# A change to a kernel

A Trainium2 kernel in raw Bass. Each change is traced through the code before it is run; then its result is given, and at the end why.

## The inputs

The reference program's inputs, by name, type and shape:

~~~text
x: float32 [6250, 256]
src: int32 [100000]
dst: int32 [100000]
edge_type_8: int32 [100000]
L0_gnn_W1: float32 [256, 128]
L0_gnn_b1: float32 [128]
L0_gnn_W2: float32 [128, 256]
L0_gnn_b2: float32 [256]
L0_ffn_router_w: float32 [8, 256]
L0_ffn_w1: float32 [8, 256, 256]
L0_ffn_b1: float32 [8, 256]
L0_ffn_w2: float32 [8, 256, 256]
L0_ffn_b2: float32 [8, 256]
L1_gnn_W: float32 [8, 256, 256]
L1_gnn_attn_src: float32 [8, 32]
L1_gnn_attn_dst: float32 [8, 32]
L1_ffn_Wr: float32 [256, 8]
L1_ffn_br: float32 [8]
L1_ffn_W1: float32 [8, 256, 512]
L1_ffn_b1: float32 [8, 512]
L1_ffn_W2: float32 [8, 512, 256]
L1_ffn_b2: float32 [8, 256]
L1_ffn_gamma: float32 [256]
L1_ffn_beta: float32 [256]
~~~

## The kernel

This version passes the check below. Parts that the changes do not touch are left out, as marked.

~~~python
from contextlib import ExitStack
import concourse.bass as bass
from concourse import mybir
ALU = mybir.AluOpType
ACT = mybir.ActivationFunctionType
F32 = mybir.dt.float32
BF16 = mybir.dt.bfloat16
I32 = mybir.dt.int32
AX = mybir.AxisListType.X
P = 128
NODES = 6250
D = 256
KD = D // P
HID = 128
EDGES = 100000
TYPES = 8
HEADS = 8
HD = D // HEADS
EXPERTS = 8
FF = 512
NT = -(-NODES // P)
NPAD = NT * P
ET = -(-EDGES // P)
STEPS = -(-(ET + NT - 1) // 16) * 16
ETP = ET + 2
SCH = -(-(STEPS + 8) // P)
PSTEPS = SCH * P
# ... lines 28 to 33 left out
ROW = D + HEADS
GT = 7
NG = NT // GT
GH = GT * P // 2
HW = HD + 1
SBS = 16
NSB = STEPS // SBS
RB = 3
LINK = P + 1
# ... lines 43 to 49 left out
        self.sem = ctx.enter_context(nc.semaphore(name))
        self.base = 0
    def lift(self, engine):
        engine.sem_inc(self.sem, 1)
        self.base = 1
    def after(self, n):
        self.base += n
class Tally:
    def __init__(self, engine, counts, start=0):
        self.engine, self.sem, self.start, self.base, self.n = engine, counts.sem, start, counts.base, 0
    def up(self):
        self.n += 1
        return 1
    def value(self):
        return self.base + self.start + self.n
def load_registers(engine, name, row, start, count, top=None):
    regs = [engine.alloc_register(f"{name}_{engine.engine.name}_{q}") for q in range(count)]
    engine.load(regs, row[0:1, bass.ds(start, count)])
    return regs if top is None else [engine.snap(r, min_val=0, max_val=top) for r in regs]
# ... lines 69 to 88 left out
def gnn_ffn_kernel(nc, x, src, dst, typ, src_e, dst_first, dst_firsts, g_w1, g_b1, g_w2, g_b2, m_rw, m_w1, m_b1,
# ... lines 90 to 92 left out
    def sb(name, shape, dt=F32, where=ctx):
        return where.enter_context(nc.sbuf_tensor(name, shape, dt))
    def sig(name):
        return Count(ctx, nc, name)
    with ctx:
        t_gcn = [nc.dram_tensor(f"t_gcn{k}", (NPAD, HID), F32, kind="Internal").ap() for k in range(2)]
        t_msg = nc.dram_tensor("t_msg", (NPAD * TYPES, ROW), F32, kind="Internal").ap()
        t_same = nc.dram_tensor("t_same", (PSTEPS, LINK), F32, kind="Internal").ap()
        t_same8 = nc.dram_tensor("t_same8", (PSTEPS // SBS, SBS, HEADS, LINK), F32, kind="Internal").ap()
        t_near = nc.dram_tensor("t_near", (PSTEPS // SBS, SBS * P), BF16, kind="Internal").ap()
# ... lines 103 to 109 left out
        big = sb("big", [P, NT * ROW])
# ... lines 111 to 115 left out
        through = sb("through", [1, PSTEPS])
# ... lines 117 to 119 left out
        iota = sb("iota", [P, P])
        ident = sb("ident", [P, P])
        iota8m = sb("iota8m", [P, 8])
        ones = sb("ones", [1, P])
        minus_p = sb("minus_p", [P, 1])
        dinv = sb("dinv", [P, NT])
# ... lines 126 to 131 left out
        ps = [psum[:, b, :] for b in range(8)]
        s_in = sig("s_in")
        s_out = sig("s_out")
        s_pool = sig("s_pool")
        s_dve = sig("s_dve")
        s_act = sig("s_act")
        s_pe = sig("s_pe")
        s_row = [sig(f"s_row{j}") for j in range(RB * SBS)]
        s_stage = sig("s_stage")
        s_used = sig("s_used")
        s_clear = sig("s_clear")
        s_hot = sig("s_hot")
        s_added = sig("s_added")
        s_ld = [sig(f"s_ld{j}") for j in range(4)]
        s_same = sig("s_same")
        s_a, s_b, s_c, s_d, s_e, s_f = (sig(f"s_{k}") for k in "abcdef")
        with nc.Block() as b:
            @b.vector
            def _(v):
                for s in (s_pool, s_dve, s_act, s_pe, s_stage, s_used, s_clear, s_hot, s_added, s_a, s_b, s_c, s_d, s_e, s_f):
                    s.lift(v)
        gcn_rows = ctx.enter_context(ExitStack())
        idx1 = sb("idx1", [P, ETP], I32, gcn_rows)
# ... lines 155 to 158 left out
        w1 = sb("w1", [P, KD, HID], F32, gcn_rows)
        b1 = sb("b1", [P, HID], F32, gcn_rows)
        b2 = sb("b2", [P, D], F32, gcn_rows)
        firsts_i = sb("firsts_i", [P, -(-ETP // P)], I32, gcn_rows)
        def build_hot(v, buf, start, ramp, n=8):
            return v.tensor_tensor(buf, dloc[:, bass.ds(start, n)].unsqueeze(2).to_broadcast([P, n, P]),
                                   ramp.unsqueeze(1).to_broadcast([P, n, P]), ALU.is_equal)
        with ExitStack() as ph:
            acc = big[:, 0:NT * HID].rearrange("p (n f) -> p n f", f=HID)
            wide_acc = big[:, 0:(NT + GROUP - 1) * HID].rearrange("p (n f) -> p n f", f=HID)
# ... lines 169 to 177 stand in the diff
            s_rows = s_row[SCH:SCH + NG]
# ... lines 179 to 186 stand in the diff
                step_i = sb("step_i", [P, SCH], I32, dg)
                nid_i = sb("nid_i", [P, NT], I32, dg)
                pcol = sb("pcol", [P, 1], F32, dg)
                stepf = sb("stepf", [P, SCH], F32, dg)
                krow = sb("krow", [1, ETP], F32, dg)
                kall = dloc[:, 0:ETP]
                tf = sb("tf", [P, SCH], F32, dg)
                ti = sb("ti", [P, SCH], I32, dg)
                nf = sb("nf", [P, SCH], F32, dg)
                n128 = sb("n128", [P, SCH], F32, dg)
                raw = [[sb(f"raw{k}_{c}", [P, P], I32, dg) for c in range(SCH)] for k in range(3)]
                rowf = [[sb(f"rowf{k}_{c}", [P, P], F32, dg) for c in range(2)] for k in range(6)]
# ... lines 199 to 234 stand in the diff
                    sp.wait_ge(s_same.sem, s_same.base + 32)
# ... lines 236 to 245 stand in the diff
                        g.wait_ge(s_tile.sem, s_tile.base + 2 * p + 2)
                        for n in range(p * GT, (p + 1) * GT):
# ... lines 248 to 278 stand in the diff
                        v.wait_ge(s_row[k].sem, s_row[k].base + 48)
                        if k >= 2:
                            v.wait_ge(s_act.sem, s_act.base + k - 1)
                        r, q = [raw[m][k][:] for m in range(3)], [rowf[m][k % 2][:] for m in range(6)]
                        v.tensor_scalar(q[0], r[0], n128[:, k:k + 1], None, ALU.add).then_inc(c.sem, c.up())
                        v.tensor_copy(q[1], r[0]).then_inc(c.sem, c.up())
                        v.tensor_copy(q[2], r[2]).then_inc(c.sem, c.up())
                        v.wait_ge(c.sem, c.value())
                        v.tensor_scalar(q[4], q[0], 0.0, None, ALU.is_ge).then_inc(c.sem, c.up())
                        v.wait_ge(c.sem, c.value())
                        v.scalar_tensor_tensor(q[4], q[0], float(P - 1), q[4], ALU.is_le, ALU.mult).then_inc(c.sem, c.up())
                        v.wait_ge(c.sem, c.value())
                        v.scalar_tensor_tensor(q[5], q[1], 1.0, q[4], ALU.add, ALU.mult).then_inc(c.sem, c.up())
                        v.wait_ge(c.sem, c.value())
                        v.scalar_tensor_tensor(near[:, k, :], q[0], 1.0, q[4], ALU.add, ALU.mult).then_inc(c.sem, c.up())
                        v.tensor_tensor(same[:, k, 1:P], q[5][:, 1:P], q[5][:, 0:P - 1], ALU.is_equal).then_inc(c.sem, c.up())
                        v.scalar_tensor_tensor(q[3], r[1], float(TYPES), r[2], ALU.mult, ALU.add).then_inc(c.sem, c.up())
                        v.wait_ge(c.sem, c.value())
# ... lines 297 to 360 stand in the diff
                    v.tensor_tensor(lntmp[:], me, mo, ALU.subtract).then_inc(c.sem, c.up())
                    v.tensor_tensor(rstd[:], ve, vo, ALU.add).then_inc(c.sem, c.up())
                    v.wait_ge(c.sem, c.value())
                    v.tensor_scalar(mean[:], mean[:], 0.5, None, ALU.mult).then_inc(c.sem, c.up())
# ... lines 365 to 367 left out
                    v.wait_ge(c.sem, c.value())
                    v.tensor_scalar(rstd[:], rstd[:], 1.0 / D, EPS, ALU.mult, ALU.add).then_inc(s_norm.sem, 1)
                    v.wait_ge(s_norm.sem, s_norm.base + 2)
# ... lines 371 to 405 stand in the diff
                        "p (h s) -> p h s", s=8)[:, :, 0]).then_inc(c.sem, c.up())
                    v.memset(big[:, NT * HID:(NT + GROUP - 1) * HID], 0.0).then_inc(c.sem, c.up())
                    v.wait_ge(s_act.sem, s_act.base + SCH)
                    v.tensor_scalar(past[:], slot[:], 911.0, None, ALU.mult).then_inc(c.sem, c.up())
                    v.tensor_scalar(fetch[:], slot[:].rearrange("p (q s) -> p q s", s=GROUP)[:, :, GROUP - 1], 3, None,
                                    ALU.arith_shift_right).then_inc(c.sem, c.up())
                    by_group = nrow[:].rearrange("p (q s) -> p q s", s=GROUP)
                    v.wait_ge(c.sem, c.value())
                    v.tensor_scalar(past[:], past[:], 16, None, ALU.arith_shift_right).then_inc(c.sem, c.up())
                    v.wait_ge(c.sem, c.value())
                    v.scalar_tensor_tensor(slot[:], past[:], -float(RING), slot[:], ALU.mult, ALU.add).then_inc(c.sem, c.up())
                    v.wait_ge(c.sem, c.value())
                    v.tensor_tensor(past[:].rearrange("p (q s) -> p q s", s=GROUP), by_group,
                                    by_group[:, :, 0:1].to_broadcast([1, PSTEPS // GROUP, GROUP]), ALU.subtract).then_inc(c.sem, c.up())
                    v.wait_ge(c.sem, c.value())
# ... lines 421 to 437 stand in the diff
                            t.wait_ge(s_act.sem, s_act.base + k)
                        for m in range(2):
                            t.transpose(ps[2][:, m * P:(m + 1) * P], rowf[2 * m][k % 2][:], ident[:])
                            t.transpose(ps[2][0:1, (m + 2) * P:(m + 3) * P], rowf[5][k % 2][:, m * (P - 1):m * (P - 1) + 1], ident[:])
                        t.transpose(ps[3][:, 0:P], rowf[3][k % 2][:], ident[:])
                        t.transpose(ps[3][0:1, 2 * P:3 * P], tf[:, k:k + 1], ident[:])
                        t.transpose(ps[3][0:1, P:2 * P], nf[:, k:k + 1], ident[:]).then_inc(s_pe.sem, 1)
# ... lines 445 to 451 left out
                    def project(n):
                        t.wait_ge(s_added.sem, s_added.base + n + 1)
                        if n >= 3:
                            t.wait_ge(s_e.sem, s_e.base + n - 2)
                        for k in range(KD):
                            m = t.matmul(ps[4 + n % 3][:, 0:HID], xnt[n % 4][:, k * P:(k + 1) * P], w1[:, k, :],
# ... lines 458 to 481 stand in the diff
                        a.wait_ge(s_pe.sem, s_pe.base + k + 2)
                        w = slice(k * P, (k + 1) * P)
                        for m, o in enumerate((dloc, typf)):
                            a.copy(o[:, w], ps[2][:, m * P:(m + 1) * P]).then_inc(s_b.sem, 1)
                        for m, o in enumerate((onward, through)):
                            a.copy(o[:, w], ps[2][0:1, (m + 2) * P:(m + 3) * P]).then_inc(s_b.sem, 1)
                        a.copy(slot[:, w], ps[3][0:1, 2 * P:3 * P]).then_inc(s_b.sem, 1)
                        a.copy(idx3[:, w], ps[3][:, 0:P]).then_inc(s_b.sem, 1)
# ... lines 490 to 495 stand in the diff
                        if n < NT:
                            a.wait_ge(s_hot.sem, s_hot.base + n + 1)
                            if n >= 4:
                                a.wait_ge(s_f.sem, s_f.base + n - 3)
# ... lines 500 to 519 stand in the diff
            s_act.after(SCH)
            s_b.after(7 * SCH)
# ... lines 522 to 535 stand in the diff
                with nc.Block() as b, ExitStack() as cv:
                    ring = sb(f"ring{conv}", [P, RING, HID], F32, cv)
                    def sums(q):
                        bank = 2 * (q % 2)
                        return psum[:, bank:bank + 2, :].rearrange("p b (r f) -> p (b r) f", f=HID)
                    @b.gpsimd
                    def _(g):
                        freed_to = g.alloc_register(f"freed{conv}")
                        freed_at = g.alloc_register(f"freed_at{conv}")
                        for p in range(HALVES):
# ... lines 546 to 550 left out
                            for j in range(min(8, ET - 8 * p)):
                                g.indirect_dma_start(out=ring[:, p % HALF_RING * 8 + j, :], out_offset=None, in_=t_gcn[conv],
                                                     in_offset=bass.IndirectOffsetOnAxis(ap=idx1[:, p * 8 + j:p * 8 + j + 1], axis=0)
                                                     ).then_inc(s_row[p % HALF_RING].sem, 16)
                    @b.sync
                    def _(sp):
                        for p in range(HALVES):
                            sp.wait_ge(s_row[p % HALF_RING].sem, s_row[p % HALF_RING].base + 128 * (p // HALF_RING) + 16 * min(8, ET - 8 * p))
                            sp.sem_inc(s_c.sem, 1)
                    def ended_by(q):
                        return 0 if q < HALVES else min(GROUP * q + GROUP - ETP + 1, NT)
                    @b.scalar
                    def _(a):
                        rows_of = t_gcn[1].rearrange("(n p) f -> p n f", p=P)
                        def store(q):
                            n = slice(ended_by(q - 1), ended_by(q))
# ... lines 567 to 650 left out
        with ExitStack() as mo:
# ... lines 652 to 657 left out
            with ExitStack() as ex:
# ... lines 659 to 664 left out
                with ExitStack() as ph:
# ... lines 666 to 698 left out
                    vector_steps = []
# ... lines 700 to 974 left out
                with ExitStack() as ph:
# ... lines 976 to 991 left out
                    vector_steps = []
# ... lines 993 to 995 left out
                    with nc.Block() as b:
# ... lines 997 to 1029 left out
                            def up(i):
                                batch(t, up_of, 1, i)
                                t.wait_ge(s_flat.sem, s_flat.base + i + 1)
                                if i >= 2:
                                    t.wait_ge(s_biased.sem, s_biased.base + i - 1)
                                e = t.snap(up_of[i % 8], min_val=0, max_val=EXPERTS - 1)
                                for k in range(KD):
                                    m = t.matmul(ps[2 + i % 2][:, 0:D], xt[i % 3][:, k * P:(k + 1) * P], w1[:, e, k, :],
                                                 start=(k == 0), stop=(k == KD - 1))
                                m.then_inc(s_up.sem, 1)
# ... lines 1040 to 1082 left out
                        def _(v):
# ... lines 1084 to 1086 left out
                            def bias(i):
# ... lines 1088 to 1155 left out
            with ExitStack() as ph:
# ... lines 1157 to 1162 left out
                rows = [sb(f"a_rows{k}", [P, TYPES, HEADS, HW], F32, ph) for k in range(2)]
                s_comb, s_eps, s_seen, s_spread, s_inv, s_norm = (sig(f"s_p_{k}") for k in ("comb", "eps", "seen", "spread", "inv", "norm"))
                s_turned, s_flat, s_wide, s_left, s_right, s_attn = (
# ... lines 1166 to 1290 left out
            acc = big[:].rearrange("p (n w) -> p n w", w=ROW)
            with ExitStack() as ph:
                ring = xs_ring[:].rearrange("p (s h c) -> p s h c", h=HEADS, c=HW)
                hot = [sb(f"a_hot{k}", [P, SBS, P], F32, ph) for k in range(2)]
                near = [sb(f"a_near{k}", [P, SBS * P], BF16, ph) for k in range(2)]
# ... lines 1296 to 1351 left out
                with nc.Block() as b:
# ... lines 1353 to 1363 left out
                    def _(sp):
# ... lines 1365 to 1368 left out
                        def nodes(n):
# ... lines 1370 to 1384 left out
                    def _(a):
# ... lines 1386 to 1403 left out
                        def tables(n):
                            if n >= 2:
                                a.wait_ge(s_chain.sem, chain(n - 2, "behind"))
                            at = slice(n * SBS, (n + 1) * SBS)
                            a.copy(thru[n % 2][:, :, 1:SBS + 1],
                                   through[:, at].unsqueeze(1).to_broadcast([1, HEADS, SBS])).then_inc(s_linked.sem, 1)
                            a.copy(onw[n % 2][:, :, 1:SBS + 1], onward[:, at].unsqueeze(1).to_broadcast([1, HEADS, SBS])).then_inc(s_linked.sem, 1)
                        for k in range(-1, NSB + 1):
# ... lines 1412 to 1415 left out
                                a.wait_ge(s_cross.sem, cross(k, "sum"))
# ... lines 1417 to 1423 left out
                                a.wait_ge(s_cross.sem, cross(k, "rows"))
# ... lines 1425 to 1430 left out
                            if 0 <= k < NSB:
                                a.wait_ge(s_chain.sem, chain(k, "fall"))
                                a.activation(fade[:], fade[:], ACT.Exp,
                                             scale=joined[0:1, k * SBS:k * SBS + 1]).then_inc(s_fade.sem, 1)
# ... lines 1435 to 1516 left out
                    def _(v):
# ... lines 1518 to 1543 left out
                                v.wait_ge(s_cross.sem, cross(n - 2, "sum"))
# ... lines 1545 to 1584 left out
                        def weigh(q):
                            n, h = divmod(q, 2)
                            v.wait_ge(s_soft.sem, s_soft.base + 2 * n + 1)
                            rows = ring[:, slots(n, h), :, 0:HD]
# ... lines 1589 to 1651 left out
        with ExitStack() as ph:
# ... lines 1653 to 1672 left out
            LAST = NODES - (NT - 1) * P
            s_div, s_res, s_var, s_root, s_ready, s_xn, s_turn, s_flat = (
                sig(f"s_t_{k}") for k in ("div", "res", "var", "root", "ready", "xn", "turn", "flat"))
            vector_steps = []
            with ExitStack() as nz, nc.Block() as b:
# ... lines 1678 to 1743 left out
                def _(a):
# ... lines 1745 to 1747 left out
                    def normalise(n):
# ... lines 1749 to 1751 left out
                        a.activation(xn[n % 4][:], xs[:, n, :], ACT.Identity, bias=shift[:, n:n + 1],
                                     scale=rstd[:, n:n + 1]).then_inc(s_xn.sem, 1)
# ... lines 1754 to 1766 left out
                def _(t):
# ... lines 1768 to 1774 left out
                    def feature_sums(n):
                        rows = P if n < NT - 1 else LAST
# ... lines 1777 to 1787 left out
            vector_steps = []
# ... lines 1789 to 1877 left out
            with nc.Block() as b:
# ... lines 1879 to 1898 left out
                def _(a):
                    with a.Fori(0, NG) as i:
                        for e in range(2):
                            for u in range(UE):
# ... lines 1903 to 1906 left out
                                a.activation(hid[0][:, f, q * GH:(q + 1) * GH], ps[u % 4][:, 0:GH], ACT.Gelu,
                                             bias=b1[e][:, f:f + 1]).then_inc(s_act.sem, 1)
# ... lines 1909 to 1971 left out
def kernel(x, src, dst, edge_type_8, L0_gnn_W1, L0_gnn_b1, L0_gnn_W2, L0_gnn_b2, L0_ffn_router_w,
# ... lines 1973 to 1991 left out
        "src_e": tiles(src, 0).T,
# ... lines 1993 to 2010 left out
    for name, a in arrays.items():
        a = np.ascontiguousarray(a)
        feeds[f"in_{name}"] = a
        args.append(nc.dram_tensor(f"in_{name}", a.shape, mybir.dt.from_np(a.dtype), kind="ExternalInput").ap())
# ... lines 2015 to 2018 left out
~~~

## The check

Each version is built for the chip and then run in the instruction-level simulator with its race detector on. The run must end, and the outputs must be finite and agree with the reference within bounds. A version can fail by a data race, a semaphore race, a deadlock, NaN or inf, wrong values, a read of memory that it has not written, or a refusal by the build. The simulator fills memory that was never written with NaN and refuses most reads of bytes that still belong to an earlier tile.

## Change 1, to the kernel above

~~~diff
--- before.py
+++ after.py
@@ -169,9 +169,10 @@
             hot_at = (NT + GROUP - 1) * HID
             hot = [big[:, hot_at + k * 8 * P:hot_at + (k + 1) * 8 * P].rearrange("p (s e) -> p s e", e=P) for k in range(2)]
             xn, xnt = ([big[:, hot_at + k * D:hot_at + (k + 1) * D] for k in range(m, m + 4)] for m in (0, 4))
-            kcmp = big[:, hot_at:hot_at + SCH * ETP].rearrange("p (c e) -> p c e", e=ETP)
+            kcmp = big[:, hot_at + 8 * D:hot_at + 8 * D + 4 * ETP].rearrange("p (c e) -> p c e", e=ETP)
             GW = GT * P
             FT = -(-ETP // P)
+            prev = big[:, hot_at + 8 * D + 4 * ETP:hot_at + 8 * D + 4 * ETP + 2 * P].rearrange("p (k e) -> p k e", e=P)
             tile_i = past[:, 0:ETP]
             first_i = nrow[:, 0:ETP]
             nodes_i = idx3[:, 0:GW]
@@ -179,8 +180,18 @@
             s_counted, s_tile, s_norm, s_deg, s_wide = s_row[37:42]
             s_got = [s_ld[1]] + s_row[42:48]
             vector_steps = []
-            EARLY = 3
-            late = {3 + GT * (p - EARLY): p for p in range(EARLY, NG)}
+            s_begun = s_row[14]
+            EARLY = 5
+            EARLY_COUNTS = {0: 1, 2: 2, 5: 3}
+            LATE_AT = EARLY * FT - 1
+            SCALED = 5
+            TABLES = {30 + 3 * k: k for k in range(SCH)}
+            LASTS = {max(0, 6 * p - 5): p for p in range(NG)}
+            SCALES = {36 + 2 * g: g for g in range(SCALED)}
+            def on_vector(p, f):
+                return p == 0 and f % 2 == 0
+            def begun_by(i, vector):
+                return sum(on_vector(k // FT, k % FT) == vector for k in range(i + 1))
             with ExitStack() as dg, nc.Block() as b:
                 iota_i = sb("iota_i", [P, P], I32, dg)
                 pcol_i = sb("pcol_i", [P, 1], I32, dg)
@@ -199,36 +210,41 @@
                 same = sb("same", [P, SCH, LINK], F32, dg)
                 near = sb("near", [P, SCH, P], BF16, dg)
                 deg = sb("deg", [P, NT], F32, dg)
-                first = sb("first", [P, FT], F32, dg)
+                first = sb("first", [P, NG, FT], F32, dg)
                 nodes_f = sb("nodes", [P, GW], F32, dg)
                 nodes = nodes_f[:]
                 nid = sb("nid", [P, NT], F32, dg)
                 began = [sb(f"began{k}", [P, GW], BF16, dg) for k in range(4)]
+                found = sb("found", [P, GT, P], BF16, dg)
                 ones_b = sb("ones_b", [P, 1], BF16, dg)
+                halves_b = sb("halves_b", [P, 1], BF16, dg)
                 zeros_b = sb("zeros_b", [1, P], BF16, dg)
                 tile_of = sb("tile_of", [P, NT], I32, dg)
                 rows = sb("rows", [P, NT, P], I32, dg)
                 below = sb("below", [P, 2, NT + 1], F32, dg)
-                prev = sb("prev", [P, 2, P], F32, dg)
                 @b.sync
                 def _(sp):
+                    sp.dma_start(firsts_i[:], dst_firsts).then_inc(s_ld[3].sem, 16)
                     sp.dma_start(first_i, dst_first).then_inc(s_ld[2].sem, 16)
-                    sp.dma_start(firsts_i[:], dst_firsts).then_inc(s_ld[3].sem, 16)
                     xr = x.rearrange("(n p) f -> p n f", p=P)
                     for g in range(NG):
                         sp.dma_start(xs[:, g * GT:(g + 1) * GT, :], xr[:, g * GT:(g + 1) * GT, :]).then_inc(s_got[g].sem, 16)
-                    sp.dma_start(idx1[:], src_e).then_inc(s_ld[0].sem, 16)
                     sp.dma_start(w1[:], g_w1.rearrange("(k p) f -> p k f", p=P)).then_inc(s_in.sem, 16)
                     sp.dma_start(gw2[:], g_w2).then_inc(s_in.sem, 16)
                     sp.dma_start(b1[:], g_b1.to_broadcast([P, HID])).then_inc(s_in.sem, 16)
                     sp.dma_start(b2[:], g_b2.to_broadcast([P, D])).then_inc(s_in.sem, 16)
-                    sp.wait_ge(s_d.sem, s_d.base + SCH)
-                    sp.dma_start(t_same.rearrange("(c p) e -> p c e", p=P), same[:]).then_inc(s_same.sem, 16)
-                    sp.dma_start(t_near.rearrange("b (j e) -> (b j) e", e=P).rearrange("(c p) e -> p c e", p=P), near[:]).then_inc(s_same.sem, 16)
+                    sp.dma_start(idx1[:], src_e).then_inc(s_ld[0].sem, 16)
                     rows_of = t_gcn[0].rearrange("(n p) f -> p n f", p=P)
                     for g in range(NG):
                         n = slice(g * GT, (g + 1) * GT)
-                        sp.wait_ge(s_wide.sem, s_wide.base + g + 1)
+                        if g == NG - 1:
+                            sp.wait_ge(s_d.sem, s_d.base + SCH)
+                            sp.dma_start(t_same.rearrange("(c p) e -> p c e", p=P), same[:]).then_inc(s_same.sem, 16)
+                            sp.dma_start(t_near.rearrange("b (j e) -> (b j) e", e=P).rearrange("(c p) e -> p c e", p=P), near[:]).then_inc(s_same.sem, 16)
+                        if g < SCALED:
+                            sp.wait_ge(s_wide.sem, s_wide.base + g + 1)
+                        else:
+                            sp.wait_ge(s_e.sem, s_e.base + (g + 1) * GT)
                         sp.dma_start(rows_of[:, n, :], acc[:, n, :]).then_inc(s_out.sem, 16)
                     sp.wait_ge(s_ld[0].sem, s_ld[0].base + 16)
                     sp.wait_ge(s_in.sem, s_in.base + 64)
@@ -236,10 +252,10 @@
                     sp.wait_ge(s_out.sem, s_out.base + 16 * NG)
                 @b.gpsimd
                 def _(g):
+                    g.iota(nodes_i, [[1, GW]], base=0, channel_multiplier=0).then_inc(s_pool.sem, 1)
+                    g.iota(tile_i, [[1, ETP]], base=0, channel_multiplier=0).then_inc(s_pool.sem, 1)
                     g.iota(iota_i[:], [[1, P]], base=0, channel_multiplier=0).then_inc(s_pool.sem, 1)
                     g.iota(pcol_i[:], [[0, 1]], base=0, channel_multiplier=1).then_inc(s_pool.sem, 1)
-                    g.iota(nodes_i, [[1, GW]], base=0, channel_multiplier=0).then_inc(s_pool.sem, 1)
-                    g.iota(tile_i, [[1, ETP]], base=0, channel_multiplier=0).then_inc(s_pool.sem, 1)
                     g.iota(step_i[:], [[P, SCH]], base=0, channel_multiplier=1).then_inc(s_pool.sem, 1)
                     g.iota(nid_i[:], [[P, NT]], base=0, channel_multiplier=1).then_inc(s_pool.sem, 1)
                     def last_rows(p):
@@ -248,31 +264,30 @@
                             g.indirect_dma_start(out=rows[:, n, :], out_offset=None, in_=dst,
                                                  in_offset=bass.IndirectOffsetOnAxis(ap=tile_of[:, n:n + 1], axis=0)
                                                  ).then_inc(s_rows[p].sem, 16)
-                    last_rows(0)
+                    for p in range(NG):
+                        last_rows(p)
                     g.wait_ge(s_c.sem, s_c.base + 4)
                     for c in range(SCH):
                         for k, a in enumerate((dst, src, typ)):
                             g.indirect_dma_start(out=raw[k][c][:], out_offset=None, in_=a,
                                                  in_offset=bass.IndirectOffsetOnAxis(ap=ti[:, c:c + 1], axis=0)
                                                  ).then_inc(s_row[c].sem, 16)
-                    for p in range(1, NG):
-                        last_rows(p)
                 @b.vector
                 def _(v):
                     c = Tally(v, s_dve)
                     def begin(p):
+                        v.wait_ge(s_stage.sem, s_stage.base + p + 1)
                         for f in range(FT):
                             i = p * FT + f
-                            if i >= 4:
-                                v.wait_ge(s_counted.sem, s_counted.base + i - 3)
-                            v.tensor_scalar(began[i % 4][:], nodes, first[:, f:f + 1], None, ALU.is_ge).then_inc(s_a.sem, 1)
-                        v.wait_ge(s_a.sem, s_a.base + p * FT + FT)
-                        v.tensor_scalar(first[:], first[:], -float(GW), None, ALU.add).then_inc(s_stage.sem, 1)
-                        v.wait_ge(s_stage.sem, s_stage.base + p + 2)
+                            if on_vector(p, f):
+                                if i >= 4:
+                                    v.wait_ge(s_counted.sem, s_counted.base + i - 3)
+                                v.tensor_scalar(began[i % 4][:], nodes, first[:, p, f:f + 1], None, ALU.is_ge).then_inc(s_a.sem, 1)
                     def count(p):
                         w = slice(p * GT + 1, p * GT + 1 + GT)
                         v.wait_ge(s_counted.sem, s_counted.base + p * FT + FT)
-                        v.tensor_scalar(below[:, 0, w], ps[7][:, 0:GT], -1.0, 0.0, ALU.add, ALU.max).then_inc(s_tile.sem, 1)
+                        by_act = sum(not on_vector(p, f) for f in range(FT))
+                        v.tensor_scalar(below[:, 0, w], ps[7][:, 0:GT], by_act * P / 2 - 1.0, 0.0, ALU.add, ALU.max).then_inc(s_tile.sem, 1)
                         v.wait_ge(s_tile.sem, s_tile.base + 2 * p + 1)
                         v.tensor_copy(tile_of[:, p * GT:(p + 1) * GT], below[:, 0, w]).then_inc(s_tile.sem, 1)
                     def tables(k):
@@ -297,64 +312,71 @@
                         v.sem_inc(s_d.sem, 1)
                     def last_ones(p):
                         w = slice(p * GT, (p + 1) * GT)
-                        found = began[p % 4][:].rearrange("p (n e) -> p n e", e=P)
+                        hit = found[:]
                         v.wait_ge(s_rows[p].sem, s_rows[p].base + 16 * GT)
-                        v.tensor_tensor(found, rows[:, w, :], nid[:, w].unsqueeze(2).to_broadcast([P, GT, P]), ALU.is_le).then_inc(c.sem, c.up())
-                        v.wait_ge(c.sem, c.value())
-                        v.tensor_reduce(below[:, 1, p * GT + 1:p * GT + 1 + GT], found, AX, ALU.add).then_inc(c.sem, c.up())
+                        v.tensor_tensor(hit, rows[:, w, :], nid[:, w].unsqueeze(2).to_broadcast([P, GT, P]), ALU.is_le).then_inc(c.sem, c.up())
+                        v.wait_ge(c.sem, c.value())
+                        v.tensor_reduce(below[:, 1, p * GT + 1:p * GT + 1 + GT], hit, AX, ALU.add).then_inc(c.sem, c.up())
+                    v.memset(ones_b[:], 1.0).then_inc(c.sem, c.up())
+                    v.memset(halves_b[:], -0.5).then_inc(c.sem, c.up())
+                    v.memset(zeros_b[:], 0.0).then_inc(c.sem, c.up())
+                    v.wait_ge(s_pool.sem, s_pool.base + 1)
+                    v.tensor_copy(nodes, nodes_i).then_inc(c.sem, c.up())
+                    v.wait_ge(s_ld[3].sem, s_ld[3].base + 16)
+                    v.tensor_scalar(first[:, 0, :], firsts_i[:], -0.5, None, ALU.add).then_inc(s_stage.sem, 1)
+                    v.wait_ge(c.sem, c.value())
+                    vector_steps.append(c.n)
+                    begin(0)
+                    for p in range(1, NG):
+                        v.tensor_scalar(first[:, p, :], firsts_i[:], -0.5 - p * GW, None, ALU.add).then_inc(s_stage.sem, 1)
+                    v.wait_ge(s_ld[2].sem, s_ld[2].base + 16)
+                    v.tensor_scalar(first_i, first_i, 7, None, ALU.arith_shift_right).then_inc(c.sem, c.up())
                     v.wait_ge(s_pool.sem, s_pool.base + 6)
-                    v.tensor_copy(nodes, nodes_i).then_inc(c.sem, c.up())
                     v.tensor_copy(krow[:], tile_i).then_inc(c.sem, c.up())
+                    v.wait_ge(c.sem, c.value())
+                    v.tensor_scalar(first_i, first_i, float(NT - 1), None, ALU.min).then_inc(c.sem, c.up())
+                    v.memset(below[:, :, 0:1], 0.0).then_inc(c.sem, c.up())
+                    v.wait_ge(c.sem, c.value())
+                    count(0)
+                    v.tensor_tensor(krow[:], krow[:], first_i, ALU.add).then_inc(c.sem, c.up())
+                    v.memset(ones[:], 1.0).then_inc(c.sem, c.up())
+                    v.wait_ge(c.sem, c.value())
+                    vector_steps.append(c.n)
                     v.tensor_copy(iota[:], iota_i[:]).then_inc(c.sem, c.up())
                     v.tensor_copy(pcol[:], pcol_i[:]).then_inc(c.sem, c.up())
                     v.tensor_copy(stepf[:], step_i[:]).then_inc(c.sem, c.up())
                     v.tensor_copy(nid[:], nid_i[:]).then_inc(c.sem, c.up())
-                    v.memset(ones[:], 1.0).then_inc(c.sem, c.up())
-                    v.memset(ones_b[:], 1.0).then_inc(c.sem, c.up())
-                    v.memset(zeros_b[:], 0.0).then_inc(c.sem, c.up())
                     v.memset(same[:, :, 0:1], 1.0).then_inc(s_c.sem, 1)
                     v.memset(same[:, :, P:LINK], 1.0).then_inc(s_c.sem, 1)
-                    v.memset(below[:, :, 0:1], 0.0).then_inc(c.sem, c.up())
-                    v.memset(prev[:], 0.0).then_inc(c.sem, c.up())
-                    v.wait_ge(s_ld[2].sem, s_ld[2].base + 16)
-                    v.tensor_scalar(first_i, first_i, 7, None, ALU.arith_shift_right).then_inc(c.sem, c.up())
+                    v.memset(prev, 0.0).then_inc(c.sem, c.up())
                     v.wait_ge(c.sem, c.value())
                     v.tensor_scalar(ident[:], iota[:], pcol[:, 0:1], None, ALU.is_equal).then_inc(c.sem, c.up())
                     v.tensor_scalar(iota8m[:], iota[:, 0:8], -8.0, None, ALU.add).then_inc(c.sem, c.up())
                     v.tensor_scalar(minus_p[:], pcol[:], -1.0, -1.0, ALU.mult, ALU.add).then_inc(s_c.sem, 1)
-                    v.tensor_scalar(first_i, first_i, float(NT - 1), None, ALU.min).then_inc(c.sem, c.up())
-                    v.wait_ge(c.sem, c.value())
-                    v.tensor_tensor(krow[:], krow[:], first_i, ALU.add).then_inc(c.sem, c.up())
+                    v.wait_ge(c.sem, c.value())
                     v.tensor_copy(prev[:, 0, 1:P], ident[:, 0:P - 1]).then_inc(c.sem, c.up())
                     v.tensor_copy(prev[:, 1, 0:1], ident[:, P - 1:P]).then_inc(c.sem, c.up())
-                    v.wait_ge(s_ld[3].sem, s_ld[3].base + 16)
-                    v.tensor_copy(first[:], firsts_i[:]).then_inc(s_stage.sem, 1)
-                    v.wait_ge(c.sem, c.value())
-                    v.wait_ge(s_stage.sem, s_stage.base + 1)
-                    vector_steps.append(c.n)
-                    begin(0)
                     v.wait_ge(s_pe.sem, s_pe.base + 1)
                     v.tensor_copy(kall[:, 0:392], ps[0][:, 0:392]).then_inc(c.sem, c.up())
                     v.tensor_copy(kall[:, 392:ETP], ps[1][:, 0:ETP - 392]).then_inc(c.sem, c.up())
                     v.wait_ge(c.sem, c.value())
-                    count(0)
-                    for k in range(SCH):
-                        v.tensor_scalar(kcmp[:, k, :], kall, stepf[:, k:k + 1], None, ALU.is_le).then_inc(c.sem, c.up())
-                    v.wait_ge(c.sem, c.value())
-                    v.tensor_reduce(tf[:], kcmp[:, :, 1:ETP], AX, ALU.add).then_inc(c.sem, c.up())
-                    v.wait_ge(c.sem, c.value())
-                    v.tensor_tensor(nf[:], stepf[:], tf[:], ALU.subtract).then_inc(c.sem, c.up())
-                    v.tensor_copy(ti[:], tf[:]).then_inc(c.sem, c.up())
-                    v.wait_ge(c.sem, c.value())
-                    v.tensor_scalar(n128[:], nf[:], -float(P), None, ALU.mult).then_inc(s_c.sem, 1)
-                    v.wait_ge(s_c.sem, s_c.base + 4)
-                    for p in range(1, EARLY):
-                        begin(p)
-                        count(p)
+                    vector_steps.append(c.n)
+                    def steps_past(k):
+                        v.tensor_scalar(kcmp[:, k % 4, 1:ETP], kall[:, 1:ETP], stepf[:, k:k + 1], 0.0, ALU.is_le, ALU.add,
+                                        accum_out=tf[:, k:k + 1]).then_inc(c.sem, c.up())
+                    def step_rows():
+                        v.wait_ge(c.sem, c.value())
+                        v.tensor_tensor(nf[:], stepf[:], tf[:], ALU.subtract).then_inc(c.sem, c.up())
+                        v.tensor_copy(ti[:], tf[:]).then_inc(c.sem, c.up())
+                        v.wait_ge(c.sem, c.value())
+                        v.tensor_scalar(n128[:], nf[:], -float(P), None, ALU.mult).then_inc(s_c.sem, 1)
+                        v.wait_ge(s_c.sem, s_c.base + 4)
                     for g in range(NG):
                         v.wait_ge(s_got[g].sem, s_got[g].base + 16)
                         for n in range(g * GT, (g + 1) * GT):
                             v.bn_stats(bn6[:, n, :], xs[:, n, :]).then_inc(c.sem, c.up())
+                        if g in EARLY_COUNTS:
+                            count(EARLY_COUNTS[g])
                     v.wait_ge(c.sem, c.value())
                     me, mo, ve, vo = (bn6[:, :, k] for k in (1, 4, 2, 5))
                     v.tensor_tensor(mean[:], me, mo, ALU.add).then_inc(c.sem, c.up())
@@ -371,35 +393,44 @@
                     v.reciprocal(rstd[:], rstd[:]).then_inc(c.sem, c.up())
                     v.wait_ge(c.sem, c.value())
                     for n in range(NT):
-                        if n % GT == 0:
-                            tables(n // GT)
+                        if n in TABLES:
+                            tables(TABLES[n])
                         if n >= 4:
                             v.wait_ge(s_hot.sem, s_hot.base + n - 3)
                         v.tensor_scalar(xn[n % 4], xs[:, n, :], mean[:, n:n + 1], rstd[:, n:n + 1],
                                         ALU.subtract, ALU.mult).then_inc(s_used.sem, 1)
-                        if n in late:
-                            begin(late[n])
-                        if n - 2 in late:
-                            count(late[n - 2])
-                        if n >= NT - 3 * NG + 1 and (NT - 1 - n) % 3 == 0:
-                            last_ones((n - NT + 3 * NG - 1) // 3)
-                    v.wait_ge(c.sem, c.value())
-                    v.sem_inc(s_deg.sem, 1)
-                    v.wait_ge(s_deg.sem, s_deg.base + 2)
-                    v.tensor_tensor(below[:, :, 1:NT + 1], below[:, :, 1:NT + 1],
-                                    ps[2][:, 0:2 * NT].rearrange("p (k n) -> p k n", k=2), ALU.subtract).then_inc(c.sem, c.up())
-                    v.wait_ge(c.sem, c.value())
-                    v.scalar_tensor_tensor(deg[:], below[:, 0, 1:NT + 1], float(P), below[:, 1, 1:NT + 1], ALU.mult, ALU.add).then_inc(c.sem, c.up())
-                    v.wait_ge(c.sem, c.value())
-                    v.tensor_scalar(deg[:], deg[:], 1.0, None, ALU.add).then_inc(s_deg.sem, 1)
-                    v.wait_ge(s_deg.sem, s_deg.base + 4)
-                    v.reciprocal(dinv[:], deg[:]).then_inc(c.sem, c.up())
+                        if n == 1:
+                            count(EARLY - 1)
+                        if 2 <= n < 2 + SCH:
+                            steps_past(n - 2)
+                        if n == 2 + SCH:
+                            step_rows()
+                        if n in (10, 17):
+                            count(EARLY + (n - 10) // GT)
+                        if n in LASTS:
+                            last_ones(LASTS[n])
+                        if n == 31:
+                            v.wait_ge(c.sem, c.value())
+                            v.sem_inc(s_deg.sem, 1)
+                        if n == 33:
+                            v.wait_ge(s_deg.sem, s_deg.base + 2)
+                            v.tensor_tensor(below[:, :, 1:NT + 1], below[:, :, 1:NT + 1],
+                                            ps[7][:, 0:2 * NT].rearrange("p (k n) -> p k n", k=2), ALU.subtract).then_inc(c.sem, c.up())
+                            v.wait_ge(c.sem, c.value())
+                            v.scalar_tensor_tensor(deg[:], below[:, 0, 1:NT + 1], float(P), below[:, 1, 1:NT + 1], ALU.mult, ALU.add).then_inc(c.sem, c.up())
+                            v.wait_ge(c.sem, c.value())
+                            v.tensor_scalar(deg[:], deg[:], 1.0, None, ALU.add).then_inc(s_deg.sem, 1)
+                        if n == 35:
+                            v.wait_ge(s_deg.sem, s_deg.base + 4)
+                            v.reciprocal(dinv[:], deg[:]).then_inc(s_deg.sem, 1)
+                            v.wait_ge(s_deg.sem, s_deg.base + 5)
+                        if n in SCALES:
+                            g = SCALES[n]
+                            w = slice(g * GT, (g + 1) * GT)
+                            v.wait_ge(s_e.sem, s_e.base + (g + 1) * GT)
+                            v.tensor_tensor(acc[:, w, :], acc[:, w, :], dinv[:, w].unsqueeze(2).to_broadcast([P, GT, HID]), ALU.mult).then_inc(s_wide.sem, 1)
                     v.tensor_tensor(ps[7][:, 0:P], iota[:], iota[:], ALU.max).then_inc(c.sem, c.up())
                     v.wait_ge(c.sem, c.value())
-                    v.wait_ge(s_e.sem, s_e.base + NT)
-                    for g in range(NG):
-                        n = slice(g * GT, (g + 1) * GT)
-                        v.tensor_tensor(acc[:, n, :], acc[:, n, :], dinv[:, n].unsqueeze(2).to_broadcast([P, GT, HID]), ALU.mult).then_inc(s_wide.sem, 1)
                     v.memset(zero_sum[:], 0.0).then_inc(c.sem, c.up())
                     v.memset(freed[:, 0:HALF_RING - 1], 0).then_inc(c.sem, c.up())
                     v.tensor_copy(freed[:, HALF_RING - 1:HALVES], krow[:, 0:(HALVES - HALF_RING + 1) * 8].rearrange(
@@ -421,17 +452,22 @@
                     vector_steps.append(c.n)
                 @b.tensor
                 def _(t):
-                    def tiles_begun(p):
-                        if p >= 1:
-                            t.wait_ge(s_tile.sem, s_tile.base + 2 * (p - 1) + 1)
-                        t.matmul(ps[7][:, 0:GT], zeros_b[0:1, :], zeros_b[0:1, 0:GT], start=True, stop=False, skip_group_check=True)
-                        for f in range(FT):
-                            i = p * FT + f
-                            t.wait_ge(s_a.sem, s_a.base + i + 1)
-                            for j in range(GT):
-                                m = t.matmul(ps[7][:, j:j + 1], began[i % 4][:, j * P:(j + 1) * P], ones_b[:],
-                                             start=False, stop=f == FT - 1, skip_group_check=True)
-                            m.then_inc(s_counted.sem, 1)
+                    def tiles_begun(i):
+                        p, f = divmod(i, FT)
+                        if f == 0:
+                            if p >= 1:
+                                t.wait_ge(s_tile.sem, s_tile.base + 2 * (p - 1) + 1)
+                            t.matmul(ps[7][:, 0:GT], zeros_b[0:1, :], zeros_b[0:1, 0:GT], start=True, stop=False, skip_group_check=True)
+                        if on_vector(p, f):
+                            t.wait_ge(s_a.sem, s_a.base + begun_by(i, True))
+                            weight = ones_b
+                        else:
+                            t.wait_ge(s_begun.sem, s_begun.base + begun_by(i, False))
+                            weight = halves_b
+                        for j in range(GT):
+                            m = t.matmul(ps[7][:, j:j + 1], began[i % 4][:, j * P:(j + 1) * P], weight[:],
+                                         start=False, stop=f == FT - 1, skip_group_check=True)
+                        m.then_inc(s_counted.sem, 1)
                     def turn_tables(k):
                         t.wait_ge(s_d.sem, s_d.base + k + 1)
                         if k >= 1:
@@ -458,24 +494,29 @@
                                          start=(k == 0), stop=(k == KD - 1))
                         m.then_inc(s_f.sem, 1)
                     t.wait_ge(s_dve.sem, s_dve.base + vector_steps[0])
+                    for i in range(FT):
+                        tiles_begun(i)
+                    t.wait_ge(s_dve.sem, s_dve.base + vector_steps[1])
                     t.matmul(ps[0][:, 0:392], ones[0:1, :], krow[0:1, 0:392], start=True, stop=True)
                     t.matmul(ps[1][:, 0:ETP - 392], ones[0:1, :], krow[0:1, 392:ETP], start=True, stop=True).then_inc(s_pe.sem, 1)
-                    for p in range(EARLY):
-                        tiles_begun(p)
+                    for i in range(FT, EARLY * FT):
+                        tiles_begun(i)
                     t.wait_ge(s_in.sem, s_in.base + 64)
+                    t.wait_ge(s_dve.sem, s_dve.base + vector_steps[2])
                     for n in range(NT + 2):
-                        if n < NT and n % GT == 0:
-                            turn_tables(n // GT)
+                        if n in TABLES:
+                            turn_tables(TABLES[n])
                         if n < NT:
                             turn(n)
                         if n >= 2:
                             project(n - 2)
-                        if n in late:
-                            tiles_begun(late[n])
-                    t.wait_ge(s_deg.sem, s_deg.base + 1)
-                    for k, lo in ((0, 1), (1, 0)):
-                        m = t.matmul(ps[2][:, 0:2 * NT], prev[:, k, :], below[:, :, lo:lo + NT], start=(k == 0), stop=(k == 1))
-                    m.then_inc(s_deg.sem, 1)
+                        if n >= 2 and n + LATE_AT - 1 < NG * FT:
+                            tiles_begun(n + LATE_AT - 1)
+                        if n == 30:
+                            t.wait_ge(s_deg.sem, s_deg.base + 1)
+                            for k, lo in ((0, 1), (1, 0)):
+                                m = t.matmul(ps[7][:, 0:2 * NT], prev[:, k, :], below[:, :, lo:lo + NT], start=(k == 0), stop=(k == 1))
+                            m.then_inc(s_deg.sem, 1)
                 @b.scalar
                 def _(a):
                     def keep_tables(k):
@@ -490,6 +531,18 @@
                         a.copy(nrow[:, w], ps[3][0:1, P:2 * P]).then_inc(s_b.sem, 1)
                         a.wait_ge(s_b.sem, s_b.base + 7 * (k + 1))
                         a.sem_inc(s_act.sem, 1)
+                    def begin(i):
+                        p, f = divmod(i, FT)
+                        if on_vector(p, f):
+                            return
+                        if f == 0 or p == 0:
+                            a.wait_ge(s_stage.sem, s_stage.base + p + 1)
+                        if i >= 4:
+                            a.wait_ge(s_counted.sem, s_counted.base + i - 3)
+                        a.activation(began[i % 4][:], nodes, ACT.Sign, bias=first[:, p, f:f + 1], scale=-1.0).then_inc(s_begun.sem, 1)
+                    a.wait_ge(s_dve.sem, s_dve.base + vector_steps[0])
+                    for i in range(EARLY * FT):
+                        begin(i)
                     a.wait_ge(s_norm.sem, s_norm.base + 1)
                     a.activation(rstd[:], rstd[:], ACT.Sqrt).then_inc(s_norm.sem, 1)
                     for n in range(NT + 2):
@@ -500,20 +553,29 @@
                             a.copy(xnt[n % 4], ps[n % 2][:, 0:D]).then_inc(s_added.sem, 1)
                         if n >= 2:
                             a.wait_ge(s_f.sem, s_f.base + n - 1)
-                            a.copy(acc[:, n - 2, :], ps[4 + (n - 2) % 3][:, 0:HID]).then_inc(s_e.sem, 1)
-                        if n % GT == 2:
-                            keep_tables(n // GT)
-                    a.wait_ge(s_deg.sem, s_deg.base + 3)
-                    a.activation(deg[:], deg[:], ACT.Sqrt).then_inc(s_deg.sem, 1)
+                            if n - 2 < SCALED * GT:
+                                a.copy(acc[:, n - 2, :], ps[4 + (n - 2) % 3][:, 0:HID]).then_inc(s_e.sem, 1)
+                            else:
+                                a.wait_ge(s_deg.sem, s_deg.base + 5)
+                                a.activation(acc[:, n - 2, :], ps[4 + (n - 2) % 3][:, 0:HID], ACT.Copy,
+                                             scale=dinv[:, n - 2:n - 1]).then_inc(s_e.sem, 1)
+                        if n >= 1 and n + LATE_AT < NG * FT:
+                            begin(n + LATE_AT)
+                        if n == 32:
+                            a.wait_ge(s_deg.sem, s_deg.base + 3)
+                            a.activation(deg[:], deg[:], ACT.Sqrt).then_inc(s_deg.sem, 1)
+                        if n - 2 in TABLES:
+                            keep_tables(TABLES[n - 2])
             s_ld[0].after(16)
             s_ld[2].after(16)
             s_ld[3].after(16)
             s_in.after(64)
             s_pool.after(6)
             s_c.after(4)
-            s_dve.after(vector_steps[1])
-            s_a.after(NG * FT)
-            s_stage.after(1 + NG)
+            s_dve.after(vector_steps[3])
+            s_a.after(begun_by(NG * FT - 1, True))
+            s_begun.after(begun_by(NG * FT - 1, False))
+            s_stage.after(NG)
             s_counted.after(NG * FT)
             s_tile.after(2 * NG)
             s_d.after(SCH)
@@ -522,14 +584,14 @@
             s_pe.after(1 + SCH)
             s_same.after(32)
             s_out.after(16 * NG)
-            s_wide.after(NG)
+            s_wide.after(SCALED)
             for k in range(SCH):
                 s_row[k].after(48)
             for g in range(NG):
                 s_got[g].after(16)
                 s_rows[g].after(16 * GT)
             s_norm.after(2)
-            s_deg.after(4)
+            s_deg.after(5)
             for k in (s_used, s_hot, s_added, s_f, s_e):
                 k.after(NT)
             for conv in range(2):
~~~

### Trace

1. The diff, hunk by hunk.
- Layout: `kcmp` shrinks to 4 slots after xn/xnt, and `prev` moves into `big`. `s_begun = s_row[14]` and the schedule dictionaries are new.
- Buffers: `first` becomes [P,7,7]; `found` and `halves_b` are added.
- Sync: DMA order changes. The last two stores wait on `s_e`, and same/near go out at g=6.
- Pool: iotas are reordered, and all `last_rows` run before the raw gathers.
- Vector: it begins only p=0 with even f. `count` gains an offset, `steps_past` uses `accum_out`, tables and lasts run at new trips of the node loop, and degree and scaling move into it.
- Tensor: tiles are issued per i with two weights, and the degree matmul moves to ps[7].
- Scalar: Sign begins, a scaled Copy, and an earlier Sqrt.
- Ends: `after` values for `s_dve`, `s_a`, `s_begun`, `s_stage`, `s_wide` and `s_deg`.

2. Constants: NT=49, ETP=784, SCH=7, GT=NG=7, GW=896, FT=7, and LATE_AT=34. `big` has 49*264=12936 columns. The old kcmp needed hot_at+5488, so a kernel that passes has hot_at<=7448, and hot_at is a multiple of 128 (at most 7424). New end: 7424+2048+3136+256=12864, inside. xn and xnt take hot_at to hot_at+2048, so nothing overlaps. `prev` is memset whole, waited for, then partly copied into, so no unwritten byte reaches the matmul.

3. Does the Sign count equal the old count? Sign(first-0.5-node) is -1 where node>=first and +1 elsewhere, never 0. Weighted by -0.5 it gives began-0.5. Per scalar chunk the sum is count-64, and `by_act * P / 2 - 1.0` adds 64 per chunk: by_act is 3 for p=0 (192-1) and 7 otherwise (448-1). Halves are exact in bf16, and PSUM sums are fp32. `first[:, p, :]` subtracts p*896 as the old running subtraction did. The values agree.

4. Who writes before the first read? Scalar waits `vector_steps[0]`, which covers `nodes`, ones_b, halves_b and zeros_b, then `s_stage` p+1 for `first`. The vector's early `s_pool.base + 1` must mean the nodes iota. The Trainium skill's GPSIMD page ties completion to all eight cores, and each core's queue is FIFO, so the first increment is that iota. krow, nid and stepf still wait for 6.

5. began slots. Vector takes i=0,2,4,6 and scalar the other 45. i=4 waits s_counted 1, i=5 waits 2, and i=8 (scalar reusing a vector slot) waits 5. Tensor waits `begun_by(i, True)`=1,2,3,4 on s_a, or up to 45 on s_begun. Each semaphore has one producer. s_rows is s_row[7:14], so index 14 is free here; `after` adds 4 and 45, matching.

6. Deadlock in the early part? Tensor does tiles 0..6, then waits steps[1], which vector reaches after count(0) (s_counted 7). Tile 14 needs count(1), given after bn group 0; tile 21 needs count(2) after group 2; tile 28 needs count(3) after group 5. Scalar's begin(34) needs s_counted 31, so the rstd Sqrt comes after count(3), while vector asks for the Sqrt only after all groups. No cycle.

7. Late tiles. Scalar n=1 starts i=35; tensor does it at n=2 after s_tile 9 = count(4), vector n=1, which needs 35 counts already made. count(5) at vector n=10 needs tile 41, tensor n=8. Tile 42 at tensor n=9 needs count(5); vector gets to n=10 with turn(6). count(6) at n=17 needs tile 48, tensor n=15. Progress holds.

8. Degree. Vector n=31 raises s_deg to 1, tensor n=30 waits for it and raises 2, vector n=33 raises 3, scalar n=32 raises 4, vector n=35 raises 5. Vector n=33 needs s_hot 30, turn(29), before the tensor stop. Vector n=35 needs turn(31), and scalar n=32 needs turn(32) from xn(32). Scalar n=37 first scales by dinv, after 5. No cycle, and ps[7] was last read by count(6) long before.

9. k at n=30..48 step 3. turn_tables(1) at tensor n=33 needs keep_tables(0) at scalar n=32, which needs s_deg 3 from vector n=33; of the tables, that needs tables(0) and tables(1), neither of which has an s_act wait. tables(2) at n=36 needs s_act 1. tables(6) at 48, keep at scalar n=50. Closes. The gathers start after count(6) at n=17 and need ti from step_rows at n=9, through s_c 4.

10. Banks 0 and 1: turn(0) and turn(1) rewrite them after vector copied kall. Tensor now waits `vector_steps[2]`, recorded after those copies. kall lives in dloc; its last reader is steps_past(6) at n=8, and keep_tables rewrites dloc from n=32.

11. Scaling and stores. SCALES n=44 waits s_e 35, scalar n=36. Sync waits s_wide 1..5, then s_e 42 and 49, when scalar wrote scaled rows directly. Scalar and vector scale disjoint tiles.

12. `found` is now one buffer: is last_ones(1) at n=1 ordered behind reduce(0) at n=0? count(4) stands between and waits its own s_tile increment, later on the same engine, whose queue the TensorE page calls strict FIFO. For n=7, s_hot 4 implies xn(3), later than reduce(1).

13. `kcmp[:, k % 4]`: steps_past(0) at n=2 and steps_past(4) at n=6 write slot 0. The n=6 wait s_hot 3 implies xn(2), just before steps_past(0). So no wait covers this pair, nor k=1 and 5. Nobody reads kcmp; both are vector writes, seven instructions apart, and the VectorE page says a next op starts only after the pipe empties. Final bytes are unaffected, but a detector that asks for a wait on same-engine overwrites could object. Open, as a lesser risk.

14. Operands: accum_out sums is_le plus 0 into fp32 tf, read after c.value(). Scalar Copy reads PSUM with a [P,1] fp32 scale, within the ACTIVATE form. SBUF: found adds 1792 bytes, first 168, prev frees 1024, net under 1 KiB; the total cannot be formed.

15. Forecast: semaphore counts, values and loop progress hold. The riskiest access is the kcmp overwrite, resting on the vector's in-order pipe; among cross-engine ones, turn(0) into bank 0 is closed by `vector_steps[2]`. A pass is likeliest, with a data race report on kcmp next.

Verdict before the run: it passes the check (chance of passing: 71 in 100).

### Result

The version failed with a data race.

~~~text
RaceCondition: Single-core race (core 0)
WRITE(big) without proper synchronization with prior op WRITE(big) which is DVE instruction #110, but this WRITE is only synchronized with DVE instructions through #109.
Prior Instruction I-496 : DVE TensorScalarPtr out=[dt.float32@big_set+9217:[[12936, 128], [1, 783]], dt.float32@tf_set:[[7, 128], [1, 1]]] in=[dt.float32@dloc_set+1:[[896, 128], [1, 783]], dt.float32@stepf_set:[[7, 128], [1, 1]], 0] op0=AluOpType.is_le reverse0=False op1=AluOpType.add reverse1=False apply_transpose=False is_tensor_scalar_addr=False is_scalar_tensor_tensor=False is_tensor_tensor_scan=False negate_second_output=False  update:S[s_dve]++1
Current Instruction I-507 : DVE TensorScalarPtr out=[dt.float32@big_set+9217:[[12936, 128], [1, 783]], dt.float32@tf_set+4:[[7, 128], [1, 1]]] in=[dt.float32@dloc_set+1:[[896, 128], [1, 783]], dt.float32@stepf_set+4:[[7, 128], [1, 1]], 0] op0=AluOpType.is_le reverse0=False op1=AluOpType.add reverse1=False apply_transpose=False is_tensor_scalar_addr=False is_scalar_tensor_tensor=False is_tensor_tensor_scan=False negate_second_output=False  update:S[s_dve]++1
~~~

## Trying a fix

Step 13 found this: current I-507 is `steps_past(4)` (`stepf_set+4`), prior I-496, DVE #110, `steps_past(0)`; both write `big_set+9217`, while `s_hot` proves only through #109. `k % 4` needs a completion wait before reuse; seven slots would overrun `big`. No second printed slip found.

~~~diff
--- before.py
+++ after.py
@@ -363,4 +363,6 @@
                     vector_steps.append(c.n)
                     def steps_past(k):
+                        if k == 4:
+                            v.wait_ge(c.sem, c.value())
                         v.tensor_scalar(kcmp[:, k % 4, 1:ETP], kall[:, 1:ETP], stepf[:, k:k + 1], 0.0, ALU.is_le, ALU.add,
                                         accum_out=tf[:, k:k + 1]).then_inc(c.sem, c.up())
~~~

Before slot 0 is reused, the wait proves that the four earlier `steps_past` writes have completed, so it also covers k=5 and k=6. It counts only increments already issued by the vector engine, so it adds no cycle, no increment and no space. The `found` buffer is ordered by the `s_tile` and `s_hot` waits. The remaining risk is a later fault that the first stop hid, in the table, degree or scaling schedule. Chance of passing: 83 in 100.

The patched version stopped with an error in the simulator.

~~~text
RuntimeError: Attempt to update semaphore #120 s_row14 in software dma but it must start at 0 and instead its value is 45
~~~

### A second try, on top of the first

The race on `kcmp` is gone; the run now stops at a second fault that it hid. `s_begun = s_row[14]` makes ScalarE add one for each of the 45 chunks with `on_vector` false: 49 less i=0, 2, 4, 6. `s_row14` therefore stands at 45, the message's value, when a software DMA first uses it, and that DMA requires 0. The printed GpSimd gathers show how entries of `s_row` carry such DMAs; the one on entry 14 likely lies in a left-out part. `after` moves only the Python base and resets nothing. The repair needs a count that no software DMA starts on. `s_clear` is lifted to 1 at the start, so no such DMA can first use it, and neither this block nor its printed `after` calls use it. A new semaphore would add to an unseen total, and another `s_row` entry could meet the same fault.

~~~diff
--- before.py
+++ after.py
@@ -181,5 +181,5 @@
             s_got = [s_ld[1]] + s_row[42:48]
             vector_steps = []
-            s_begun = s_row[14]
+            s_begun = s_clear
             EARLY = 5
             EARLY_COUNTS = {0: 1, 2: 2, 5: 3}
~~~

The waits use `s_begun.base`, so the start at 1 is taken in, and `s_begun.after` hands later users a base of 46, the true value. `s_row14` stays at 0 for its software DMA. No semaphore or byte is added, and the order of events in this block does not change. The risk is a left-out use of `s_clear` that ignores its base, or a fault in a later phase; both look less likely than a pass. Chance of passing: 86 in 100.

The patched version passed the check.

The pass confirms both repairs together; the `kcmp` wait cleared the race alone, in the first try. No run on a chip was made. The wait orders the reuse, and the change stays whole. "neither this block nor its printed `after` calls use it" is proven only for printed lines. That `s_clear` is idle in the left-out ones was inferred. The software DMA that first uses `s_row14` is not printed either; only the message shows it.

## Why change 1 failed

The rule comes from the race message: on the vector engine, a same-engine overwrite needs a wait or an explicit drain that covers the earlier write. The earlier kernel gave each k its own slot (`SCH * ETP`), so no two of these writes shared bytes.

The second fault has its own rule, from the second message: a semaphore that a software DMA updates must stand at 0 when such a DMA first uses it. Before the change, no printed line made a compute engine count on `s_row[14]`. The printed compute counts taken from `s_row` were entries 37 to 41. `s_clear` is lifted by `lift`, which also sets its base to 1, so its counts start from a base that is already kept.

For the `kcmp` overwrite alone, a chip would very likely be unharmed. No printed line reads the new `kcmp`, and each k accumulates into its own `tf` column, so the order of these writes changes no value (not run). For that overwrite the added wait mainly satisfies the check.

The trace in hindsight. Step 13 found the exact pair and the right wait arithmetic, then left it "Open, as a lesser risk", and step 15 forecast a pass. It assumed that an in-order vector pipe would satisfy the detector. It also used the VectorE page one-sidedly: that page calls the DRAIN gap "not a data-visibility fence" and says an unheld next op starts earlier.

The code pointed the other way. `last_ones` puts `v.wait_ge(c.sem, c.value())` between dependent vector instructions, and step 12 searched for just such a wait before closing `found`. "Nobody reads kcmp" settles the values, not a write-after-write check. The patched version passed with no wait added for `found`, which agrees with step 12.

Step 13 was right to name only k=0/4 and k=1/5 as uncovered: k=2/6 reuses slot 2, but `last_ones(2)` at n=7 waits on `c.value()` between them.

Step 5 missed the second fault. It called index 14 "free here" because `s_rows` is `s_row[7:14]`, and matched `after` at 45. That shows that nothing else printed counts on it in this block. It does not show who uses the semaphore later, or that a base of 45 would do for that user.

To carry over. When a scratch buffer that the vector engine writes is cut to fewer slots than its loop has trips, look for a wait or an explicit drain that covers the earlier write of each reused slot, even on that one engine and even if nothing reads the data. A wait that reaches only the instruction just before that write does not count.

When a compute engine borrows a semaphore, look at its later users too. A tracked base does not help a software DMA that must find it at 0.
